# A change to a kernel

A Trainium2 kernel in raw Bass. Each change is traced through the code before it is run; then its result is given, and at the end why.

## The inputs

The reference program's inputs, by name, type and shape:

~~~text
L0_attn_x: float32 [2, 1024, 128]
L0_attn_W_q: float32 [128, 128]
L0_attn_W_k: float32 [128, 128]
L0_attn_W_v: float32 [128, 128]
L0_attn_W_o: float32 [128, 128]
L0_ffn_ln_gamma: float32 [128]
L0_ffn_ln_beta: float32 [128]
L0_ffn_fc1_q: int32 [128, 512]
L0_ffn_fc1_scales: float32 [1, 512]
L0_ffn_fc1_bias: float32 [512]
L0_ffn_fc2_q: int32 [512, 128]
L0_ffn_fc2_scales: float32 [4, 128]
L0_ffn_fc2_bias: float32 [128]
L1_attn_ln_gamma: float32 [128]
L1_attn_ln_beta: float32 [128]
L1_attn_Wq: float32 [128, 128]
L1_attn_bq: float32 [128]
L1_attn_Wk: float32 [128, 128]
L1_attn_bk: float32 [128]
L1_attn_Wv: float32 [128, 128]
L1_attn_bv: float32 [128]
L1_attn_Wo: float32 [128, 128]
L1_attn_bo: float32 [128]
L1_attn_mu: float32 [1, 1, 1, 1]
L1_ffn_w_gate: int32 [384, 128]
L1_ffn_w_up: int32 [384, 128]
L1_ffn_w_down: int32 [128, 384]
L2_attn_norm1_g: float32 [128]
L2_attn_norm1_b: float32 [128]
L2_attn_qkv_w: float32 [384, 128]
L2_attn_proj_w: float32 [128, 128]
L2_attn_proj_b: float32 [128]
L2_attn_norm2_g: float32 [128]
L2_attn_norm2_b: float32 [128]
L2_attn_fc1_w: float32 [512, 128]
L2_attn_fc1_b: float32 [512]
L2_attn_fc2_w: float32 [128, 512]
L2_attn_fc2_b: float32 [128]
L2_ffn_gate_w: float32 [16, 128]
L2_ffn_gate_bias: float32 [16]
L2_ffn_gate_proj: float32 [16, 176, 128]
L2_ffn_up_proj: float32 [16, 176, 128]
L2_ffn_down_proj: float32 [16, 128, 176]
L2_ffn_shared_gate_w: float32 [352, 128]
L2_ffn_shared_up_w: float32 [352, 128]
L2_ffn_shared_down_w: float32 [128, 352]
L3_attn_Wq: float32 [128, 128]
L3_attn_bq: float32 [128]
L3_attn_Wk: float32 [128, 128]
L3_attn_bk: float32 [128]
L3_attn_Wv: float32 [128, 128]
L3_attn_bv: float32 [128]
L3_attn_Wo: float32 [128, 128]
L3_attn_bo: float32 [128]
L3_ffn_Wr: float32 [128, 8]
L3_ffn_br: float32 [8]
L3_ffn_W1: float32 [8, 128, 512]
L3_ffn_b1: float32 [8, 512]
L3_ffn_W2: float32 [8, 512, 128]
L3_ffn_b2: float32 [8, 128]
~~~

## The kernel

This version passes the check below. Parts that the changes do not touch are left out, as marked.

~~~python
import concourse.bass as bass
from concourse import mybir
from contextlib import ExitStack
F32 = mybir.dt.float32
BF16 = mybir.dt.bfloat16
F32R = mybir.dt.float32r
I32 = mybir.dt.int32
ALU = mybir.AluOpType
ACT = mybir.ActivationFunctionType
AX = mybir.AxisListType
P = 128
D = 128
B = 2
S = 1024
TOK = B * S
NT = TOK // P
CH = 512
NC = TOK // CH
TPC = CH // P
# ... lines 20 to 24 left out
QH = S // CH
# ... lines 26 to 40 left out
NARENA = 32768
# ... lines 42 to 46 left out
RW = dict(fc2b=0, bv1=128, bo1=256, pb2=384, fc2b2=512, bkv3=640, bo3=896)
NROWS = 1024
WM = dict(q0=0, qs0=1, k0=2, ks0=3, v0=4, o0=5, q1=6, k1=7, v1=8, o1=9, q2=10, kv2=11, p2=13,
          q3=14, kv3=15, o3=17)
NW = 18
def sandwich(nc, x, w, cols, rows, rope, fc1q, fc2q, s2row, l1int, l2fc, r2w, r2b, moe2, moe2sel,
             r3w, r3b, moe3a, moe3b, consts, out):
    ctx = ExitStack()
    with ctx:
# ... lines 56 to 60 left out
        XH = sb("XH", [P, TOK])
        XN = sb("XN", [P, TOK])
        with nc.sbuf_tensor("SHARED", [P, NARENA + TOK], F32) as shared:
            pass
        ROUNDED = [(a, b, sb(f"ROUNDED{a}", [P, b - a], F32R)) for a, b in zip(PIECES, PIECES[1:])]
        ARENA, hT = shared[:, 0:NARENA], shared[:, NARENA:NARENA + TOK]
# ... lines 67 to 81 left out
        W = sb("W", [P, NW, D])
# ... lines 83 to 92 left out
        NMX, NBX = sb("NMX", [P, NT]), sb("NBX", [P, NT])
# ... lines 94 to 97 left out
        def bank(i, a=0, b=CH):
            return PS[:, i * CH + a:i * CH + b]
# ... lines 100 to 106 left out
        def chunk(buf, c):
            if isinstance(c, int):
                return buf[:, c * CH:(c + 1) * CH]
            return buf[:, bass.ds(c * CH, CH)]
# ... lines 111 to 142 left out
        v_own = sem("v_own")
# ... lines 144 to 147 left out
        k_root, pw_own = sem("k_root"), sem("pw_own")
        xn_ready = sem("xn_ready")
        xt_ready = sem("xt_ready")
        h_ready = sem("h_ready")
# ... lines 152 to 154 left out
        class Own:
# ... lines 156 to 160 left out
            def wait(self):
                self.eng.wait_ge(self.s, self.n)
            def link(self, ins):
                self.mark(ins)
                self.wait()
        class Edge:
            def __init__(self, name, slot=None, y=None, y_at=(4, 5, 6, 7), t_at=(0, 1, 0, 1), add=None,
                         inner=False, turn=True, eps2=None, keep=False, scale=1.0, bias=None, split=False,
# ... lines 169 to 171 left out
                self.scale, self.bias, self.split, self.pool_apply = scale, bias, split, pool_apply
# ... lines 173 to 175 left out
            def count(self, c, counted):
                return sum(counted(edges[n]) for n, k in ORDER[:ORDER.index((self.name, c)) + 1])
            def n_y(self, c):
                return self.count(c, lambda e: e.norm_y)
            def n_x(self, c):
                return self.count(c, lambda e: e.turn)
            def n_keep(self, c):
                return self.count(c, lambda e: e.keep)
            def n_scale(self, c):
                return self.count(c, lambda e: e.turn and not e.pool_apply)
# ... lines 186 to 201 left out
            for t in tiles(c):
                ins = dve.bn_aggr(mv[:, t, :], st[:, t * 6:t * 6 + 6])
            return ins
        def dve_y(dve, own, e, c):
            e.wait_y(dve, c)
            if e.add is not None:
                own.wait()
                own.link(dve.scalar_tensor_tensor(out=chunk(XH, c), in0=bank(e.y_at[c]), scalar=e.add,
                                                  in1=chunk(XH, c), op0=ALU.mult, op1=ALU.add))
            dve_stats(dve, own, STY, MVY[:, e.slot], e.y_tile, c).then_inc(y_var, 1)
        def dve_x(dve, own, e, c):
            if e.norm_y:
                dve.wait_ge(y_root, e.n_y(c))
                for t in tiles(c):
                    ins = dve.scalar_tensor_tensor(out=tile(X, t), in0=e.y_tile(t), scalar=RSY[:, e.slot, t:t + 1],
                                                   in1=tile(X, t), op0=ALU.mult, op1=ALU.add)
                ins.then_inc(x_sum, 1)
                dve.wait_ge(x_sum, e.n_y(c))
            elif e.inner:
                e.wait_y(dve, c)
                own.link(dve.tensor_tensor(chunk(XH, c), chunk(XH, c), bank(e.y_at[c]), ALU.add))
            else:
                dve.wait_ge(x_in[c], 16)
            if e.turn:
                dve_stats(dve, own, STX, MVX, lambda t: tile(e.stream(), t), c).then_inc(x_var, 1)
        def dve_keep(dve, own, e, c):
            dve.wait_ge(k_root, e.n_keep(NC - 1) // NC)
            for t in tiles(c):
                ins = dve.tensor_scalar(tile(XH, t), tile(X, t), MVX[:, t, 0:1], RSK[:, t:t + 1],
                                        ALU.subtract, ALU.mult)
            own.mark(ins)
        def dve_shift(dve, own, c):
            own.link(dve.tensor_tensor(SHP[:, :, :], MVY[:, :, four(c), 0].rearrange("p e t -> p t e"),
                                       RSY[:, :, four(c)].rearrange("p e t -> p t e"), ALU.mult))
            own.link(dve.tensor_reduce(out=SHT[:, four(c)], in_=SHP[:, :, :], axis=AX.X, op=ALU.add))
            x3 = chunk(X, c).rearrange("p (t d) -> p t d", d=D)
            dve.tensor_tensor(x3, x3, SHT[:, four(c)].unsqueeze(2).broadcast_to([P, TPC, D]), ALU.subtract)\
               .then_inc(x_done, 1)
        def dve_edge(dve, own, e, before=lambda c: None):
            for s in range(NC + 1):
# ... lines 242 to 245 left out
                if 0 <= s - 1 < NC:
                    dve_x(dve, own, e, s - 1)
            for c in range(NC if e.keep else 0):
                dve_keep(dve, own, e, c)
        def pool_y(own, e, c):
            pool, k = own.eng, four(c)
            pool.wait_ge(y_var, e.n_y(c))
            own.link(pool.tensor_scalar(VEY[:, k], MVY[:, e.slot, k, 1], 1.0, EPS, ALU.mult, ALU.add))
            pool.tensor_tensor(RSY[:, e.slot, k], VEY[:, k], ROOT[:, k], ALU.pow).then_inc(y_root, 1)
        def pool_x(own, e, c):
            pool, k = own.eng, four(c)
            a, b = (1.0, EPS) if e.eps2 is None else (1.0 + EPS2[e.eps2], EPS * EPS2[e.eps2])
            pool.wait_ge(x_var, e.n_x(c))
            own.mark(pool.tensor_scalar(NMX[:, k], MVX[:, k, 0], -1.0, None, ALU.mult))
            own.link(pool.tensor_scalar(VEX[:, k], MVX[:, k, 1], a, b, ALU.mult, ALU.add))
            own.link(pool.tensor_tensor(RSX[:, k], VEX[:, k], ROOT[:, k], ALU.pow))
            if e.pool_apply:
                for t in tiles(c):
                    ins = pool.tensor_scalar(tile(XN, t), tile(e.stream(), t), NMX[:, t:t + 1], RSX[:, t:t + 1],
                                             ALU.add, ALU.mult)
                ins.then_inc(xn_ready, 1)
            else:
                pool.tensor_tensor(NBX[:, k], NMX[:, k], RSX[:, k], ALU.mult).then_inc(x_scale, 1)
# ... lines 269 to 272 left out
        def pool_edge(own, e):
            for s in range(NC + 1):
                if e.norm_y and s < NC:
                    pool_y(own, e, s)
                if 0 <= s - 1 < NC:
                    pool_x(own, e, s - 1)
            if e.keep:
                pool_keep(own)
        def act_apply(act, e, c):
            act.wait_ge(x_scale, e.n_scale(c))
            for t in tiles(c):
                ins = act.activation(tile(XN, t), tile(e.stream(), t), ACT.Identity, scale=RSX[:, t:t + 1],
                                     bias=NBX[:, t:t + 1])
            ins.then_inc(xn_ready, 1)
        def act_turned(act, e, c):
            act.wait_ge(xt_ready, e.n_x(c))
            src = bank(e.t_at[c])
            if e.split:
                act.activation(chunk(XH, c), src, ACT.Copy)
                ins = act.activation(chunk(hR, c), src, ACT.Copy)
            elif e.bias is None:
                ins = act.activation(chunk(hT, c), src, ACT.Copy)
            else:
                ins = act.activation(chunk(hT, c), src, ACT.Identity, scale=e.scale, bias=e.bias)
            ins.then_inc(h_ready, 1)
# ... lines 298 to 310 left out
        def pe_turn_x(pe, e, c):
            pe.wait_ge(xn_ready, e.n_x(c))
            for t in tiles(c):
                ins = pe.transpose(bank(e.t_at[c], t % TPC * D, t % TPC * D + D), tile(XN, t), ident[:, :])
            ins.then_inc(xt_ready, 1)
        def pe_edge(pe, e, then=lambda c: None):
            for c in range(NC):
                pe_turn_x(pe, e, c)
# ... lines 319 to 321 left out
        A = {}
        def sems(L, names):
            for nm in names.split():
                A[L, nm] = sem(f"L{L}_{nm}")
        COMMON = "proj qf rope part0 res part1 part2 vt vall q_wr ld0 ld1 vg o_sb aT aTs "
# ... lines 327 to 357 left out
        def pe_values(pe, L, c, vbias):
            if vbias is not None:
                pe_bias(pe, bank(4 + c), vbias, D)
            for t in tiles(c):
                dst = PS[:, 4 * CH + t * D:4 * CH + (t + 1) * D]
                ins = pe.matmul(dst, tile(hT, t), W[:, WM[f"v{L}"], :], start=vbias is None,
# ... lines 364 to 378 left out
        def pe_qkv0(pe):
            pe_turn_x(pe, edges[0], 0)
            pe_turn_x(pe, edges[0], 1)
            pe.wait_ge(w_in, 16)
            for c in range(NC):
                if c == 0:
                    pe.wait_ge(h_ready, 1)
                elif c == 1:
                    pe_turn_x(pe, edges[0], 2)
                    pe_turn_x(pe, edges[0], 3)
                    pe.wait_ge(h_ready, NC)
                else:
                    pe.wait_ge(A[0, "qf"], 2 * (c - 1))
                for m, name in enumerate(("q0", "qs0", "k0", "ks0")):
                    ins = pe.matmul(qkv0_bank(c, m), W[:, WM[name], :], chunk(hT, c), start=True, stop=True)
# ... lines 394 to 423 left out
        def pe_qkv1(pe, e):
            for c in range(NC):
                pe_turn_x(pe, e, c)
                pe.wait_ge(h_ready, e.n_x(c))
                pe_values(pe, 1, c, RW["bv1"])
                if c:
                    pe.wait_ge(A[1, "qf"], 2 * c)
                pe.matmul(bank(2), W[:, WM["q1"], :], chunk(hT, c), start=True, stop=True)
                pe.matmul(bank(3), W[:, WM["k1"], :], chunk(hT, c), start=True, stop=True)\
                  .then_inc(A[1, "proj"], 1)
        def act_qkv1(act, c):
# ... lines 435 to 438 left out
            for m in range(2):
                act.activation(QF[m], bank(2 + m), ACT.Identity, bias=col(("bq1", "bk1")[m]))\
# ... lines 441 to 490 left out
        def pe_attention_end(pe, L, out_w, bias):
# ... lines 492 to 501 left out
            for c in range(NC):
                pe.wait_ge(A[L, "aTs"], c + 1)
                for t in tiles(c):
                    pe_y(pe, t, [(tile(hT, t), W[:, WM[out_w], :])], bias)
                if c + 2 < NC:
                    turn(c + 2)
        def pe_y(pe, t, pairs, bias, at=4 * CH, ready=None):
            dst = PS[:, at + t * D:at + (t + 1) * D]
            if bias is not None and t % TPC == 0:
                pe_bias(pe, PS[:, at + t * D:at + t * D + CH], bias, D)
            for n, (a, b) in enumerate(pairs):
                ins = pe.matmul(dst, a, b, start=bias is None and n == 0,
                                stop=n == len(pairs) - 1 and (bias is None or t % TPC == TPC - 1))
            if t % TPC == TPC - 1:
                ins.then_inc(ready or y_ready, 1)
        def act_attention_end(act, L):
            for c in range(NC):
                act.wait_ge(A[L, "aT"], c + 1)
                act.activation(chunk(hT, c), bank(c % 2), ACT.Copy).then_inc(A[L, "aTs"], 1)
# ... lines 521 to 911 left out
        HID4 = [arena(23552 + 2048 * i, 2048).rearrange("p (m n) -> p m n", n=CH) for i in range(2)]
        LI = arena(0, 1152).bitcast(I32)
        LF = arena(1152, 1152)
        L2A = arena(22720, 512)
        L2B = arena(32256, 512)
# ... lines 917 to 943 left out
        def late(eng, upto):
            for part in range(upto + 1):
                eng.wait_ge(late_in[part], 16 * N_LATE[part])
        def sp_late(sp):
            sp.wait_ge(A[1, "pv"], QH * KT * NG)
            for part, loads in enumerate((
                    ((LI, l1int),),
                    ((L2A, l2fc[:, 0:512]), (L2B, l2fc[:, 512:1024]), (arena(3328, 48), r2w), (arena(3376, H + D), r2b)),
# ... lines 952 to 954 left out
            late(sp, 2)
            last = R2 * (NC - 1)
            for part, e0, e1 in ((3, 0, 2), (4, 2, 4), (5, 4, E3)):
                k = slice(e0 * F3, e1 * F3)
                sp.wait_ge(A[5, "gm"], last + min(R2, SHARED5 - (-e1 * F3 // P)))
                if part == 5:
                    sp.wait_ge(A[5, "um"], N5)
                sp.dma_start(M3A[:, k], moe3a[:, k]).then_inc(late_in[part], 16)
                sp.wait_ge(A[5, "um"], last + min(R2, SHARED5 - (-(18880 - 17984 + e1 * F3) // P)))
                if part == 4:
                    sp.wait_ge(A[5, "um"], N5)
                    sp.dma_start(SEL3, r3w.bitcast(BF16)).then_inc(late_in[part], 16)
                sp.dma_start(M3B[:, k], moe3b[:, k]).then_inc(late_in[part], 16)
            for part in (3, 4, 5):
                sp.wait_ge(late_in[part], 16 * N_LATE[part])
        YB = {n: NC * n for n in range(9)}
        def ffn_sems(n):
            for nm in ("f_w", "f_mm", "f_act"):
# ... lines 973 to 996 stand in the diff
            for m in range(4):
                act.wait_ge(A[n, "f_mm"], 4 * c + m + 1)
                act.activation(hid[c % 2][:, m, :], bank(2 + m % 2), func, bias=bias(m),
                               scale=scale(m) if scale else 1.0).then_inc(A[n, "f_act"], 1)
        def dve_dequant0(dve):
            dve.wait_ge(f0_in, 48)
            dve.tensor_scalar(FW1, FQ1, 128.0, None, ALU.subtract)
            dve.scalar_tensor_tensor(out=FW2, in0=FQ2, scalar=128.0, in1=FS2, op0=ALU.subtract,
                                     op1=ALU.mult).then_inc(A[1, "f_w"], 1)
        for nm in ("w", "mm", "sg", "mul"):
            A[3, nm] = sem(f"S3_{nm}")
        M3 = 3
        HID3 = [work(1536 * i, 1536).rearrange("p (m n) -> p m n", n=CH) for i in range(2)]
        SG3 = [work(3072 + 512 * i, 512) for i in range(2)]
        def pe_glu(pe, e):
            def down(c):
                pe.wait_ge(A[3, "mul"], M3 * c + M3)
                for i in range(TPC):
                    pe_y(pe, TPC * c + i, [(HID3[c % 2][:, m, i * P:i * P + P],
                                            LF[:, 768 + m * D:768 + m * D + D]) for m in range(M3)], None)
            for c in range(NC):
                pe_turn_x(pe, e, c)
                if c == 0:
                    pe.wait_ge(A[3, "w"], 1)
                pe.wait_ge(h_ready, e.n_x(c))
                for m in range(M3):
# ... lines 1023 to 1025 left out
                    pe.matmul(bank(2), LF[:, m * P:m * P + P], chunk(hT, c), start=True, stop=True)\
# ... lines 1027 to 1029 left out
                    pe.matmul(bank(3), LF[:, 384 + m * P:384 + m * P + P], chunk(hT, c),
                              start=True, stop=True).then_inc(A[3, "mm"], 1)
                if c:
                    down(c - 1)
            down(NC - 1)
# ... lines 1035 to 1044 left out
                dve.wait_ge(A[3, "mm"], 2 * n + 2)
                if m == 0 and c >= 2:
                    dve.wait_ge(y_ready, YB[3] + c - 1)
                dve.tensor_tensor(HID3[c % 2][:, m, :], SG3[n % 2], bank(3), ALU.mult)\
                   .then_inc(A[3, "mul"], 1)
        NJ = 3 * NC
        T1 = [work(512 * i, 512) for i in range(2)]
        T2 = [work(1024 + 512 * i, 512) for i in range(2)]
        QFT = work(2048, TOK)
        KF = work(4096, TOK)
        VF = work(6144, NT * 130).rearrange("p (t e) -> p t e", e=130)
        KVB = [work(8224 + 144 * i, 144) for i in range(2)]
        RD = work(8512, 32)
        for nm in ("mm", "exp", "feat", "kv", "kvb", "l_mm", "o", "aT", "aTs", "pj"):
            A[4, nm] = sem(f"S4_{nm}")
        for nm in ("mm", "exp", "vf", "feat", "kv", "kvb", "aT", "aTs"):
            A[6, nm] = sem(f"S6_{nm}")
        def job_bank(c, i):
# ... lines 1063 to 1069 stand in the diff
                if c == 0:
# ... lines 1071 to 1077 stand in the diff
                    for k in range(2 if i else 0):
                        t = TPC * c + 2 * (i - 1) + k
                        ins = pe.matmul(job_bank(c, i)[:, k * 256:k * 256 + 256], tile(hT, t),
                                        W[:, WM["kv2"]:WM["kv2"] + 2, :].rearrange("p a b -> p (a b)"),
                                        start=True, stop=True)
                    ins.then_inc(A[4, "mm"], 1)
            def kv(b):
                pe.wait_ge(A[4, "feat"], 3 * QH * (b + 1))
                for k in range(KT):
                    t = b * KT + k
                    ins = pe.matmul(bank(4 + 2 * b, 0, D + 1), tile(KF, t), VF[:, t, 0:D + 1],
                                    start=k == 0, stop=k == KT - 1)
                ins.then_inc(A[4, "kv"], 1)
# ... lines 1091 to 1097 stand in the diff
                                        KVB[c // QH], start=True, stop=True)
                    ins.then_inc(A[4, "l_mm"], 1)
            def turn(c):
                pe.wait_ge(A[4, "o"], 2 * c + 2)
                for t in tiles(c):
                    ins = pe.transpose(bank(c % 2, t % TPC * D, t % TPC * D + D), tile(XN, t), ident[:, :])
                ins.then_inc(A[4, "aT"], 1)
            def project(c):
# ... lines 1106 to 1129 stand in the diff
                src, t1 = job_bank(c, i), T1[j % 2]
                act.wait_ge(A[4, "mm"], j + 1)
                if i:
                    t = TPC * c + 2 * (i - 1)
                    act.activation(VF[:, t:t + 2, 0:D], pair_view(src, 1), ACT.Copy)
                    src, t1 = pair_view(src, 0), pair_view(t1, 0)
                if j >= 2:
                    act.wait_ge(A[4, "feat"], j - 1)
                act.activation(t1, src, ACT.Exp).then_inc(A[4, "exp"], 1)
        def dve_linear(dve, own, c):
            for i in range(3):
                j = 3 * c + i
                src, t1, t2 = job_bank(c, i), T1[j % 2], T2[j % 2]
                dst = chunk(QFT, c)
                if i:
                    at = c * CH + (i - 1) * 256
                    dst = KF[:, at:at + 256].rearrange("p (t e) -> p t e", t=2)
                    src, t1, t2 = pair_view(src, 0), pair_view(t1, 0), pair_view(t2, 0)
                dve.wait_ge(A[4, "exp"], j + 1)
# ... lines 1149 to 1156 stand in the diff
            dve.tensor_scalar(KVB[b][:, D:D + H], HEADM, bank(4 + 2 * b, D, D + 1), None, ALU.mult)\
               .then_inc(A[4, "kvb"], 1)
        def act_linear_norm(act):
            for c in range(NC):
                act.wait_ge(A[4, "aT"], c + 1)
                act.activation(chunk(hT, c), bank(c % 2), ACT.Copy).then_inc(A[4, "aTs"], 1)
        def dve_linear_norm(dve, own, c):
            r = RD.rearrange("p (t h) -> p t h", t=2)
            for i in range(2 * c, 2 * c + 2):
                dve.wait_ge(A[4, "l_mm"], i + 1)
                v = bank(2 + i % 2).rearrange("p (t e) -> p t e", t=2)
                if i:
                    dve.wait_ge(A[4, "o"], i)
                own.link(dve.tensor_scalar(r, v[:, :, D:D + H], 1e-6, None, ALU.add))
                own.link(dve.reciprocal(r, r))
                dve.tensor_tensor(XN[:, i * 256:i * 256 + 256].rearrange("p (t h d) -> p t h d", t=2, h=H),
                                  v[:, :, 0:D].rearrange("p t (h d) -> p t h d", h=H),
# ... lines 1174 to 1183 left out
        def pe_lin_features(pe, c, part):
            if part == 0:
                pe.wait_ge(h_ready, edges[6].n_x(c))
                if c:
                    pe.wait_ge(A[6, "vf"], 2 * c)
                pe.matmul(bank(6), W[:, WM["q3"], :], chunk(hT, c), start=True, stop=True).then_inc(A[6, "mm"], 1)
            else:
                pe.wait_ge(A[6, "exp"], 3 * c + 1)
            kv = W[:, WM["kv3"]:WM["kv3"] + 2, :].rearrange("p a b -> p (a b)")
            pe_bias(pe, bank(7 - part), RW["bkv3"], 2 * D)
            for k in range(2):
                t = TPC * c + 2 * part + k
                ins = pe.matmul(bank(7 - part, k * 256, k * 256 + 256), tile(hT, t), kv, start=False, stop=k == 1)
            ins.then_inc(A[6, "mm"], 1)
        def act_lin_features(act, c, part):
            if part == 0:
                act.wait_ge(A[6, "mm"], 3 * c + 1)
                if c:
                    act.wait_ge(A[6, "feat"], 3 * c)
                act.activation(TA6[0], bank(6), ACT.Exp, bias=col("bq3"))
                act.activation(TA6[1], bank(6), ACT.Relu, bias=col("bq3")).then_inc(A[6, "exp"], 1)
# ... lines 1205 to 1207 left out
            if part:
                act.wait_ge(A[6, "feat"], 3 * c + 1)
            act.activation(t1, src[:, :, 0:D], ACT.Exp)
            act.activation(t2, src[:, :, 0:D], ACT.Relu).then_inc(A[6, "exp"], 1)
            if c == 2 and part == 0:
                act.wait_ge(A[6, "kv"], 1)
            t = TPC * c % KT + 2 * part
            act.activation(VF6[:, t:t + 2, :], src[:, :, D:2 * D], ACT.Copy).then_inc(A[6, "vf"], 1)
        def dve_lin_features(dve, c, part):
            b = c % QH
            if part == 0:
# ... lines 1219 to 1221 left out
                dve.scalar_tensor_tensor(out=QF6[:, b * CH:b * CH + CH], in0=TA6[0], scalar=1.0, in1=TA6[1],
                                         op0=ALU.min, op1=ALU.add).then_inc(A[6, "feat"], 1)
# ... lines 1224 to 1226 left out
            dve.scalar_tensor_tensor(out=KF6[:, at:at + 256], in0=t1, scalar=1.0, in1=t2,
                                     op0=ALU.min, op1=ALU.add).then_inc(A[6, "feat"], 1)
        def pe_lin_kv(pe, b):
            pe.wait_ge(A[6, "feat"], 6 * b + 6)
# ... lines 1231 to 1233 left out
            ins.then_inc(A[6, "kv"], 1)
        def dve_lin_kv(dve, b):
            dve.wait_ge(A[6, "kv"], b + 1)
# ... lines 1237 to 1245 left out
        def pe_lin_proj(pe, b):
            for c in range(QH * b, QH * b + QH):
                pe.wait_ge(A[6, "aTs"], c + 1)
                for t in tiles(c):
                    pe_y(pe, t, [(tile(hT, t), W[:, WM["o3"], :])], RW["bo3"], at=(6 + c % QH - c) * CH)
        def act_lin_out(act, b):
            for c in range(QH * b, QH * b + QH):
                act.wait_ge(A[6, "aT"], c + 1)
                act.activation(chunk(hT, c), bank(6 + c % QH), ACT.Copy).then_inc(A[6, "aTs"], 1)
        def dve_top_k(dve, own, vals, e, k, sel, best, tmp, nt=NT):
# ... lines 1256 to 1280 left out
        for n in (5, 7):
            for nm in ("lg", "sc", "sc2", "cw", "cwT", "cwTs") if n == 7 else ("lg", "sc", "cw", "cwT", "cwTs"):
                A[n, nm] = sem(f"S{n}_{nm}")
# ... lines 1284 to 1288 left out
        def pe_logits(pe, c):
            pe.wait_ge(h_ready, edges[5].n_x(c))
# ... lines 1291 to 1309 left out
        def dve_clear5(dve, own):
# ... lines 1311 to 1314 left out
            own.wait()
# ... lines 1316 to 1357 left out
        def dve_route5_c(dve, own, b):
            own.wait()
# ... lines 1360 to 1370 left out
        def dve_route5_d(dve, own, b):
            own.wait()
# ... lines 1373 to 1377 left out
        for nm in ("htl", "w", "w_own", "gm", "um", "sg", "t", "p", "hi", "h", "dm", "ot"):
            A[5, nm] = sem(f"S5_{nm}")
        HL5 = [work_rounded(512 * i, 512) for i in range(2)]
        TM5 = [work(1024 + 512 * i, 512) for i in range(2)]
        HD5 = [work_rounded(2048 + 512 * i, 512) for i in range(2)]
        OT5 = work(3072, TOK)
        spare = KS_ALL[:, :, :, :].rearrange("p a b n -> p (a b n)").bitcast(F32)
        PR5 = [spare[:, CH * i:CH * i + CH] for i in range(2)]
        SG5 = [spare[:, CH * (2 + i):CH * (3 + i)] for i in range(2)]
        for nm in ("htl", "w", "w_own"):
            A[7, nm] = sem(f"S7_{nm}")
        def pool_split_weights(pool, stage, n, raw, hi, rest):
            pool.tensor_copy(hi, raw).then_inc(A[stage, "w_own"], 1)
            pool.wait_ge(A[stage, "w_own"], n + 1)
            pool.tensor_tensor(rest, raw, hi.bitcast(F32), ALU.subtract).then_inc(A[stage, "w"], 1)
        RP = 5
        ORDER5 = [22, 23, 24] + list(range(22))
# ... lines 1395 to 1401 stand in the diff
            return (R2 - SHARED5) * c + max(0, r - SHARED5)
        def pool_split5(pool, m, k):
            raw, hi, rest = dict(g=(MG, MGH, MGL), u=(MU, MUH, MUL), d=(MD, MDH, MDL))[m]
            at = slice(k * RP * P, (k + 1) * RP * P)
            pool_split_weights(pool, 5, W5[m, k], raw[:, at], hi[:, at], rest[:, at])
        def pe_split5(pe, c, r, names):
            k = ORDER5[r] // RP
            if c == 0 and (r == 0 or ORDER5[r - 1] // RP != k):
                pe.wait_ge(A[5, "w"], max(W5[m, k] for m in names) + 1)
        def pool_rest_of_h(pool, n, c):
            pool.wait_ge(h_ready, edges[n].n_x(c))
            pool.tensor_tensor(chunk(HTL[n], c), chunk(XH, c), chunk(hR, c).bitcast(F32), ALU.subtract)\
                .then_inc(A[n, "htl"], 1)
        def pe_parts(pe, dst, w, x, start, stop):
            pe.matmul(dst, w[0], x[0], start=start, stop=False)
            pe.matmul(dst, w[0], x[1], start=False, stop=False)
            return pe.matmul(dst, w[1], x[0], start=False, stop=stop)
# ... lines 1419 to 1424 left out
        def pe_moe5(pe):
            def down(i):
                c, r = divmod(i, R2)
                pe.wait_ge(A[5, "h"], i + 1)
                pe_split5(pe, c, r, "d")
                if r == 0 and c:
                    pe.wait_ge(A[5, "ot"], c)
                k = slice(ORDER5[r] * D, ORDER5[r] * D + D)
                pe_parts(pe, bank(5), (MDH[:, k], MDL[:, k]), (HD5[i % 2], HL5[i % 2]),
                         r == 0, r == R2 - 1).then_inc(A[5, "dm"], 1)
            for i in range(N5):
                c, r = divmod(i, R2)
                x = (chunk(hR, c), chunk(HTL[5], c))
# ... lines 1438 to 1447 left out
                if r >= SHARED5:
# ... lines 1449 to 1452 left out
                    ins = pe.matmul(bank(4), SEL2[:, k], chunk(CWT, c), start=True, stop=True)
                ins.then_inc(A[5, "um"], 1)
                if i >= 2:
                    down(i - 2)
                pe_beside_moe5(pe, c, r)
            down(N5 - 2)
            down(N5 - 1)
        def pe_beside_moe5(pe, c, r):
# ... lines 1461 to 1464 left out
            if c and r == (9 if c == 3 else 4):
                if c == 3:
                    pe.wait_ge(A[7, "lgs"], 2)
                elif c == 2:
                    pe.wait_ge(A[6, "vf"], 2)
                pe_turn_y(pe, edges[6], c - 1, OT5, A[5, "ot"], c)
            if c and r == (17 if c == 3 else 9):
                pe_turn_x(pe, edges[6], c - 1)
# ... lines 1473 to 1482 left out
            if c == 3 and r == 4:
                pe_turn_x(pe, edges[7], 0)
            if c == 3 and r == 5:
                pe_turn_x(pe, edges[7], 1)
# ... lines 1487 to 1492 left out
        def act_moe5(act):
# ... lines 1494 to 1498 left out
            def out(c):
                act.wait_ge(A[5, "dm"], R2 * c + R2)
                act.activation(chunk(OT5, c), bank(5), ACT.Copy).then_inc(A[5, "ot"], 1)
            for i in range(N5):
# ... lines 1503 to 1506 left out
                elif i >= 2:
# ... lines 1508 to 1563 left out
        def dve_beside_moe5(dve, own, c, r):
# ... lines 1565 to 1574 left out
            if c and r == (12 if c == 3 else 6):
                dve_x(dve, own, edges[6], c - 1)
# ... lines 1577 to 1585 left out
            if c == 3 and r == 0:
                dve_x(dve, own, edges[7], 0)
            if c == 3 and r == 1:
                dve_x(dve, own, edges[7], 1)
# ... lines 1590 to 1598 left out
        def pool_from_moe5(pool, pw):
            pool_y(pw, edges[6], 0)
            pool_x(pw, edges[6], 0)
            pool_y(pw, edges[6], 1)
            pool_x(pw, edges[6], 1)
            for c in range(2):
                pool_y(pw, edges[7], c)
            for c in range(2):
                pool_x(pw, edges[7], c)
            pool_y(pw, edges[6], 2)
            pool_x(pw, edges[6], 2)
# ... lines 1610 to 1614 left out
            pool_y(pw, edges[6], 3)
            pool_x(pw, edges[6], 3)
# ... lines 1617 to 1622 left out
            for c in range(2, 4):
                pool_y(pw, edges[7], c)
            for c in range(2, 4):
                pool_x(pw, edges[7], c)
            for c in range(2, 4):
                pool_rest_of_h(pool, 7, c)
            for c in range(NC):
                pool_y(pw, edges["end"], c)
# ... lines 1631 to 1634 left out
        for nm in ("hm", "ge", "hi", "lo", "w2", "wr", "ye", "ca", "cb", "cc", "acc", "lgs"):
# ... lines 1636 to 1652 left out
        def pe_logits7(pe, c):
            pe.wait_ge(h_ready, edges[7].n_x(c))
# ... lines 1655 to 1700 left out
        def pe_moe7(pe):
            pe.wait_ge(A[7, "cwTs"], 1)
            pe_turn_y(pe, edges[6], 3, OT5, A[5, "ot"], NC)
            def second(i):
# ... lines 1705 to 1713 left out
                pe_parts(pe, bank(3 + n % 2), (M3BH[:, at], M3BL[:, at]), (HG7[i % RING7], HL7[i % RING7]),
                         k == 0, k == 3).then_inc(A[7, "w2"], 1)
            def spread(n):
# ... lines 1717 to 1723 left out
                pe.matmul(bank(5), SEL3[:, e * P:e * P + P], chunk(CWT, c), start=True, stop=True)\
                  .then_inc(A[7, "wr"], 1)
            for i in range(N7 + 8):
                c, m = divmod(i, M7)
                if i < N7:
# ... lines 1729 to 1735 left out
                    pe_parts(pe, bank(i % 3), (M3AH[:, at], M3AL[:, at]), (chunk(hR, c), chunk(HTL[7], c)),
# ... lines 1737 to 1743 left out
        def pe_beside_moe7(pe, c, m):
# ... lines 1745 to 1748 left out
            if c == 0 and m == 10:
                pe.wait_ge(A[6, "vf"], 5)
                pe_turn_x(pe, edges[6], 3)
# ... lines 1752 to 1761 left out
            if c == 1 and m == 9:
                pe_turn_x(pe, edges[7], 2)
            if c == 1 and m == 10:
                pe_turn_x(pe, edges[7], 3)
# ... lines 1766 to 1778 left out
        def act_moe7(act):
            for i in range(N7 + 5):
                c, m = divmod(i, M7)
                if i < N7:
# ... lines 1783 to 1785 left out
                    act.activation(GE7[i % RING7], bank(i % 3), ACT.Gelu, bias=col("eb1", m)).then_inc(A[7, "ge"], 1)
                if 1 <= i < N7 + 1:
                    n = i - 1
                    act.wait_ge(A[7, "ge"], n + 1)
                    if n >= RING7:
                        act.wait_ge(A[7, "w2"], n - RING7 + 1)
                    act.activation(HG7[n % RING7], GE7[n % RING7], ACT.Copy).then_inc(A[7, "hi"], 1)
                if i % 4 == 0 and 8 <= i:
                    n = (i - 8) // 4
                    act.wait_ge(A[7, "w2"], 4 * n + 4)
                    if n >= 2:
                        act.wait_ge(A[7, "cb"], n - 1)
                    act.activation(YE7[n % 2], bank(3 + n % 2), ACT.Identity, bias=col("eb2", n % E3))\
# ... lines 1799 to 1823 left out
        def dve_moe7(dve, own):
            dve_y(dve, own, edges[6], 3)
            dve_x(dve, own, edges[6], 3)
            def station(n, k):
# ... lines 1828 to 1833 left out
                elif k == 1:
# ... lines 1835 to 1839 left out
                elif k == 2:
# ... lines 1841 to 1844 left out
                    dst = chunk(ACC7, c) if e == 0 else CC7
                    dve.tensor_tensor(dst, CB7, bank(5), ALU.mult).then_inc(A[7, "cc"], 1)
                elif e:
                    dve.wait_ge(A[7, "cc"], n + 1)
                    dve.tensor_tensor(chunk(ACC7, c), chunk(ACC7, c), CC7, ALU.add).then_inc(A[7, "acc"], 1)
            for i in range(N7 + 9):
                c, m = divmod(i, M7)
                if i < N7:
                    dve.wait_ge(A[7, "hi"], i + 1)
                    if i >= RING7:
                        dve.wait_ge(A[7, "w2"], i - RING7 + 1)
# ... lines 1856 to 1861 left out
        def dve_end(dve, own, c):
            dve_y(dve, own, edges["end"], c)
            dve_x(dve, own, edges["end"], c)
            dve_shift(dve, own, c)
        def dve_beside_moe7(dve, own, c, m):
# ... lines 1867 to 1879 left out
            if c == 1 and m == 3:
                dve_x(dve, own, edges[7], 2)
            if c == 1 and m == 5:
                dve_x(dve, own, edges[7], 3)
# ... lines 1884 to 1894 left out
            if c == 2 and m == 18:
                dve_x(dve, own, edges["end"], 0)
# ... lines 1897 to 1899 left out
            if c == 2 and m == 22:
                dve_x(dve, own, edges["end"], 1)
# ... lines 1902 to 1904 left out
            if c == 3 and m == 18:
                dve_x(dve, own, edges["end"], 2)
                dve_shift(dve, own, 2)
        edges = {0: Edge(0, t_at=(0, 1, 2, 3)),
                 1: Edge(1, 0, y_ready, eps2=1, keep=True, scale=col("g0"), bias=col("b0")),
                 2: Edge(2, 1, y_ready, add=0.5, eps2=2, scale=col("g1"), bias=col("bb1")),
                 3: Edge(3, 2, y_ready),
                 4: Edge(4, 3, y_ready, eps2=1, keep=True, scale=col("g2a"), bias=col("b2a")),
                 "4b": Edge("4b", None, A[4, "pj"], inner=True, scale=col("g2b"), bias=col("b2b")),
# ... lines 1914 to 1917 left out
        def turned(n):
            return edges[n].n_x(NC - 1)
# ... lines 1920 to 1922 left out
        def _(sp):
# ... lines 1924 to 1946 left out
        def _(pool):
# ... lines 1948 to 1950 left out
            pw = Own(pool, pw_own)
            pw.mark(pool.memset(ROOT[:, :], -0.5))
# ... lines 1953 to 1955 left out
                                   base=0, pattern=[[-1, P]], channel_multiplier=1).then_inc(cbase, 1)
            for par in range(2):
                pool.memset(Vg[par][:, :, :, HD:VC], 0.0).then_inc(p_own, 1)
                pool.wait_ge(p_own, 3 + par)
                ins = pool.memset(Vg[par][:, :, :, HD:HD + 1], 1.0)
            ins.then_inc(p_own, 1)
            pool.wait_ge(p_own, 5)
            pool_edge(pw, edges[0])
            split(pool, 0)
            pool.wait_ge(A[0, "vall"], NC)
            pool_bias_rows(pw)
            pool_attend0(pool)
            pool.wait_ge(A[0, "vg"], NG)
            pool_fill1(pool)
            pool_edge(pw, edges[1])
            pool_edge(pw, edges[2])
            pool.wait_ge(A[1, "vall"], NC)
# ... lines 1973 to 1987 stand in the diff
        @block.tensor
        def _(pe):
            pe.wait_ge(cbase, NBASE)
            pe_qkv0(pe)
            pe_attend0(pe)
            pe_attention_end(pe, 0, "o0", None)
            pe.wait_ge(A[1, "f_w"], 1)
            pe.wait_ge(cbase, NBASE + 1)
            pe_ffn(pe, 1, edges[1], FW1, FW2, HID0, RW["fc2b"])
            pe_qkv1(pe, edges[2])
            pe.wait_ge(A[1, "qf"], 2 * NC)
            pe.wait_ge(A[1, "vall"], NC)
            pe.wait_ge(A[1, "ld0"], LD)
# ... lines 2001 to 2008 stand in the diff
                pe_logits(pe, QH * b)
                pe_logits(pe, QH * b + 1)
            late(pe, 2)
            pe.wait_ge(A[5, "sc"], B)
            pe_moe5(pe)
            pe_moe7(pe)
        @block.scalar
        def _(act):
            act_edge(act, edges[0])
            act.wait_ge(c_in, 48)
            act_split(act, 0, 0)
            act_stack0(act)
            act_split(act, 0, 1)
            for c in range(NC):
                act_values(act, 0, c)
            act_attend0(act)
            act_attention_end(act, 0)
# ... lines 2026 to 2033 left out
            act_rolled(act, edges["4b"], lambda c: act_ffn(act, 4, c, HID4, ACT.Gelu, None,
# ... lines 2035 to 2048 left out
        def _(dve):
# ... lines 2050 to 2055 left out
            dve.wait_ge(c_in, 48)
            dve_mu_rows(dve, own)
            dve_attend0(dve)
            dve_edge(dve, own, edges[1])
            dve_edge(dve, own, edges[2])
            for c in range(NC):
                dve_qkv1(dve, c)
            dve_gated(dve)
            dve.wait_ge(late_in[0], 16 * N_LATE[0])
            dve.tensor_scalar(LF, LI, 1.0 / 127.0, None, ALU.mult).then_inc(A[3, "w"], 1)
            dve_edge(dve, own, edges[3])
            dve_glu(dve, 0)
            dve.memset(VF[:, :, D:D + 1], 1.0)
            late(dve, 1)
            e4 = edges[4]
            for c in range(NC):
                if c + 1 < NC:
                    dve_glu(dve, c + 1)
# ... lines 2074 to 2092 stand in the diff
            dve_route5_a(dve, own, 0)
            dve_route5_b(dve, own, 0)
            dve_route5_c(dve, own, 0)
            dve_route5_d(dve, own, 0)
            dve_moe5(dve, own)
            dve_moe7(dve, own)
_OUTS = [((B, S, D), "float32")]
def layout(inputs):
    import numpy as np
    f = {k: np.ascontiguousarray(v) for k, v in inputs.items()}
    swap = np.arange(D) ^ 1
    T = lambda a: a.T
    w = [T(f["L0_attn_W_q"]), T(f["L0_attn_W_q"][swap]), T(f["L0_attn_W_k"]), T(f["L0_attn_W_k"][swap]),
         T(f["L0_attn_W_v"]), T(f["L0_attn_W_o"]),
         T(f["L1_attn_Wq"]), T(f["L1_attn_Wk"]), T(f["L1_attn_Wv"]), T(f["L1_attn_Wo"]),
         T(f["L2_attn_qkv_w"][0:128]), T(f["L2_attn_qkv_w"][128:256]), T(f["L2_attn_qkv_w"][256:384]),
         T(f["L2_attn_proj_w"]),
# ... lines 2110 to 2151 left out
    down = rows_of(f["L2_ffn_down_proj"].transpose(0, 2, 1), T(f["L2_ffn_shared_down_w"]))
    moe2 = np.stack([T(rows_of(f["L2_ffn_gate_proj"], f["L2_ffn_shared_gate_w"])),
                     T(rows_of(f["L2_ffn_up_proj"], f["L2_ffn_shared_up_w"])), tiles(down)])
# ... lines 2155 to 2188 left out
~~~

## The check

Each version is built for the chip and then run in the instruction-level simulator with its race detector on. The run must end, and the outputs must be finite and agree with the reference within bounds. A version can fail by a data race, a semaphore race, a deadlock, NaN or inf, wrong values, a read of memory that it has not written, or a refusal by the build. The simulator fills memory that was never written with NaN and refuses most reads of bytes that still belong to an earlier tile.

## Change 1, to the kernel above

~~~diff
--- before.py
+++ after.py
@@ -973,24 +973,26 @@
                 A[n, nm] = sem(f"S{n}_{nm}")
         ffn_sems(1)
         ffn_sems(4)
+        def pe_ffn_up(pe, n, e, w1, c):
+            pe_turn_x(pe, e, c)
+            pe.wait_ge(h_ready, e.n_x(c))
+            for u in range(4 * c, 4 * c + 4):
+                if u >= 2:
+                    pe.wait_ge(A[n, "f_act"], u - 1)
+                m = u % 4
+                pe.matmul(bank(2 + u % 2), w1[:, m * P:m * P + P], chunk(hT, c), start=True, stop=True)\
+                  .then_inc(A[n, "f_mm"], 1)
+        def pe_ffn_down(pe, n, w2, hid, bias, c):
+            pe.wait_ge(A[n, "f_act"], 4 * c + 4)
+            for i in range(TPC):
+                pe_y(pe, TPC * c + i, [(hid[c % 2][:, m, i * P:i * P + P], w2[:, m * D:m * D + D])
+                                       for m in range(4)], bias)
         def pe_ffn(pe, n, e, w1, w2, hid, bias):
-            def down(c):
-                pe.wait_ge(A[n, "f_act"], 4 * c + 4)
-                for i in range(TPC):
-                    pe_y(pe, TPC * c + i, [(hid[c % 2][:, m, i * P:i * P + P], w2[:, m * D:m * D + D])
-                                           for m in range(4)], bias)
             for c in range(NC):
-                pe_turn_x(pe, e, c)
-                pe.wait_ge(h_ready, e.n_x(c))
-                for u in range(4 * c, 4 * c + 4):
-                    if u >= 2:
-                        pe.wait_ge(A[n, "f_act"], u - 1)
-                    m = u % 4
-                    pe.matmul(bank(2 + u % 2), w1[:, m * P:m * P + P], chunk(hT, c), start=True, stop=True)\
-                      .then_inc(A[n, "f_mm"], 1)
+                pe_ffn_up(pe, n, e, w1, c)
                 if c:
-                    down(c - 1)
-            down(NC - 1)
+                    pe_ffn_down(pe, n, w2, hid, bias, c - 1)
+            pe_ffn_down(pe, n, w2, hid, bias, NC - 1)
         def act_ffn(act, n, c, hid, func, scale, bias):
             if c >= 2:
                 act.wait_ge(y_ready, YB[n] + c - 1)
@@ -1063,7 +1065,7 @@
             return bank(2 + (3 * c + i) % 2)
         def pair_view(v, half):
             return v.rearrange("p (t e) -> p t e", t=2)[:, :, half * D:half * D + D]
-        def pe_linear(pe, e):
+        def pe_linear(pe, e, e_ffn):
             def jobs(c):
                 pe_turn_x(pe, e, c)
                 pe.wait_ge(h_ready, e.n_x(c))
@@ -1071,7 +1073,9 @@
                     late(pe, 1)
                 for i in range(3):
                     j = 3 * c + i
-                    if j >= 2:
+                    if c == NC - 1 and i < 2:
+                        pe.wait_ge(A[4, "o"], 4 - i)
+                    elif j >= 2:
                         pe.wait_ge(A[4, "feat"], j - 1)
                     if i == 0:
                         ins = pe.matmul(job_bank(c, i), W[:, WM["q2"], :], chunk(hT, c), start=True, stop=True)
@@ -1091,7 +1095,11 @@
             def out(c):
                 pe.wait_ge(A[4, "kvb"], c // QH + 1)
                 for i in range(2 * c, 2 * c + 2):
-                    if i >= 2:
+                    if i in (0, 1):
+                        pe.wait_ge(A[4, "feat"], 9 - i)
+                    elif i in (4, 5):
+                        pe.wait_ge(A[4, "feat"], NJ - 5 + i)
+                    else:
                         pe.wait_ge(A[4, "o"], i - 1)
                     for k in range(2):
                         ins = pe.matmul(bank(2 + i % 2, k * 256, k * 256 + D + H), tile(QFT, 2 * i + k),
@@ -1106,24 +1114,30 @@
                 pe.wait_ge(A[4, "aTs"], c + 1)
                 for t in tiles(c):
                     pe_y(pe, t, [(tile(hT, t), W[:, WM["p2"], :])], RW["pb2"], ready=A[4, "pj"])
-            for c in range(QH + 1):
-                jobs(c)
+            jobs(0)
+            jobs(1)
             kv(0)
-            jobs(QH + 1)
-            pe.wait_ge(A[4, "feat"], NJ)
+            jobs(2)
             out(0)
             out(1)
-            kv(1)
+            jobs(3)
             turn(0)
             turn(1)
+            kv(1)
             project(0)
             project(1)
             out(2)
             out(3)
             turn(2)
             turn(3)
+            pe.wait_ge(A[4, "aTs"], 3)
+            pe_ffn_up(pe, 4, e_ffn, L2A, 0)
             project(2)
             project(3)
+            for c in range(1, NC):
+                pe_ffn_up(pe, 4, e_ffn, L2A, c)
+                pe_ffn_down(pe, 4, L2B, HID4, RW["fc2b2"], c - 1)
+            pe_ffn_down(pe, 4, L2B, HID4, RW["fc2b2"], NC - 1)
         def act_linear(act, c):
             for i in range(3):
                 j = 3 * c + i
@@ -1149,8 +1163,6 @@
                 own.link(dve.tensor_scalar(t2, t1, 1.0, None, ALU.min))
                 dve.scalar_tensor_tensor(out=dst, in0=src, scalar=1.0, in1=t2, op0=ALU.add, op1=ALU.max)\
                    .then_inc(A[4, "feat"], 1)
-            if c == QH:
-                dve_kv_blocks(dve, 0)
         def dve_kv_blocks(dve, b):
             dve.wait_ge(A[4, "kv"], b + 1)
             dve.tensor_tensor(KVB[b][:, 0:D], bank(4 + 2 * b, 0, D), BLOCKM, ALU.mult)
@@ -1395,7 +1407,6 @@
         SHARED5 = 3
         SPLITS5 = [("g", 4), ("u", 4), ("d", 4), ("g", 0), ("u", 0), ("d", 0), ("g", 1), ("u", 1), ("d", 1),
                    ("g", 2), ("u", 2), ("d", 2), ("g", 3), ("u", 3), ("d", 3)]
-        EARLY5 = 11
         W5 = {piece: n for n, piece in enumerate(SPLITS5)}
         def weighted(i):
             c, r = divmod(i, R2)
@@ -1973,15 +1984,28 @@
             pool_values1(pool)
             pool_edge(pw, edges[3])
             pool_edge(pw, edges[4])
+            late(pool, 2)
+            pieces = iter(SPLITS5)
+            def pool_splits(count):
+                for _ in range(count):
+                    pool_split5(pool, *next(pieces))
+            pool_splits(2)
             pool_edge(pw, edges["4b"])
-            late(pool, 2)
-            for m, k in SPLITS5[0:EARLY5]:
-                pool_split5(pool, m, k)
-            pool_edge(pw, edges[5])
+            pool_splits(6)
+            pool_y(pw, edges[5], 0)
+            pool_splits(3)
+            pool_y(pw, edges[5], 1)
+            pool_splits(1)
+            pool_x(pw, edges[5], 0)
+            pool_splits(1)
+            pool_y(pw, edges[5], 2)
+            pool_x(pw, edges[5], 1)
+            pool_y(pw, edges[5], 3)
+            pool_x(pw, edges[5], 2)
+            pool_x(pw, edges[5], 3)
             pool_rest_of_h(pool, 5, 0)
             pool.wait_ge(A[5, "cw"], 1)
-            for m, k in SPLITS5[EARLY5:]:
-                pool_split5(pool, m, k)
+            pool_splits(2)
             for c in range(1, NC):
                 pool_rest_of_h(pool, 5, c)
             pool_from_moe5(pool, pw)
@@ -2001,8 +2025,7 @@
             pe_gated(pe)
             pe_attention_end(pe, 1, "o1", RW["bo1"])
             pe_glu(pe, edges[3])
-            pe_linear(pe, edges[4])
-            pe_ffn(pe, 4, edges["4b"], L2A, L2B, HID4, RW["fc2b2"])
+            pe_linear(pe, edges[4], edges["4b"])
             for b in range(B):
                 pe_turn_x(pe, edges[5], QH * b)
                 pe_turn_x(pe, edges[5], QH * b + 1)
@@ -2074,19 +2097,25 @@
                 dve_y(dve, own, e4, c)
                 if c:
                     dve_x(dve, own, e4, c - 1)
+            dve_linear(dve, own, 0)
             dve_x(dve, own, e4, NC - 1)
-            for c in range(NC):
-                dve_linear(dve, own, c)
-            for c in range(NC):
-                dve_keep(dve, own, e4, c)
+            dve_linear(dve, own, 1)
+            dve_kv_blocks(dve, 0)
+            dve_linear(dve, own, 2)
             dve_linear_norm(dve, own, 0)
             dve_linear_norm(dve, own, 1)
+            dve_linear(dve, own, 3)
+            dve_keep(dve, own, e4, 0)
+            dve_keep(dve, own, e4, 1)
             dve_kv_blocks(dve, 1)
+            dve_x(dve, own, edges["4b"], 0)
+            dve_x(dve, own, edges["4b"], 1)
             dve_linear_norm(dve, own, 2)
-            dve_x(dve, own, edges["4b"], 0)
             dve_linear_norm(dve, own, 3)
-            for c in range(1, NC):
-                dve_x(dve, own, edges["4b"], c)
+            dve_keep(dve, own, e4, 2)
+            dve_keep(dve, own, e4, 3)
+            dve_x(dve, own, edges["4b"], 2)
+            dve_x(dve, own, edges["4b"], 3)
             dve_clear5(dve, own)
             dve_edge(dve, own, edges[5])
             late(dve, 2)
~~~

### Trace

1. Diff in order.
 - `pe_ffn` is split into `pe_ffn_up` (turn, banks 2/3, `f_mm`) and `pe_ffn_down` (banks 4..7).
 - `pe_linear` gains `e_ffn`. Jobs 9 and 10 now wait on `A[4,"o"]`.
 - `out` waits on `feat` for i=0,1,4,5.
 - The PE order changes: `out(0)`, `out(1)` come before `jobs(3)`, `turn(0)` and `turn(1)` come before `kv(1)`, and FFN up 0 comes before `project(2)`.
 - `dve_kv_blocks(0)` leaves `dve_linear`, and `EARLY5` is removed.
 - Pool: `late(pool, 2)` and two splits move ahead of edge 4b. Thirteen splits now precede the `cw` wait, against eleven before.
 - The PE call site is merged.
 - DVE: linear, norm, keep, kv_blocks and x(4b) are interleaved anew. The buffers are XH, XN, MVX and KVB.

2. The FFN split. The loop bodies are the same. For n=1 the order stays up(c), down(c-1), final down(3). Nothing differs there.

3. Do banks 2/3 stay protected in `pe_linear`? Job j uses bank 2+j%2.
 - Jobs 0..8 keep `feat >= j-1`.
 - `out` i=0 (bank 2) waits feat 9, so job 8 has been read. i=1 (bank 3) waits feat 8, so job 7 has been read.
 - i=2 and i=3 wait o 1 and o 2.
 - Job 9 (bank 3) waits `o >= 4`, so i=3 has been read. Job 10 (bank 2) waits `o >= 3`, so i=2 has been read. Job 11 waits feat 10, which is job 9.
 - i=4 waits 12-5+4=11 (job 10, bank 2). i=5 waits 12 (job 11, bank 3). i=6 and i=7 wait o 5 and o 6.
 - FFN up u=0,1 have no `f_act` wait, but `turn(3)` waited `o >= 8`. Each reuse has its wait.

4. Banks 0/1.
 - `turn(0)` overwrites the turn of chunk 2, and `jobs(2)` waited `h_ready`. `turn(1)` is covered by `jobs(3)`.
 - `turn(2)` and `turn(3)` follow aTs 1 and 2, waited in `project(0)` and `project(1)`.
 - The 4b turn of chunk 0 (bank 0) has `pe.wait_ge(A[4, "aTs"], 3)`. Chunk 1 (bank 1) follows aTs 4 in `project(3)`.

5. Banks 4..7.
 - `project(0)` overwrites the kv(0) bank 4. aTs 1 descends from `l_mm`, which follows `kvb >= 1`.
 - `project(2)` overwrites bank 6 after `out(2)` waited `kvb >= 2`.
 - `down(0)` writes bank 4 after up(1), whose `h_ready` means x(4b,0) has read the bank. The later downs run the same way.

6. XN and hT.
 - `dve_linear_norm(0)` writes XN chunk 0 after `l_mm`, which is after PE turned that chunk in `jobs(0)`. Chunks 2 and 3 are normalised after `jobs(3)`.
 - hT chunk c is rewritten by `act_linear_norm` after aT c+1, by which time all jobs have finished on PE (matmuls complete in order, as the Trainium skill's TensorE page states).

7. Can the new order deadlock?
 - DVE runs linear 0, x(e4,3), linear 1, kv_blocks 0, linear 2, norm 0, norm 1, linear 3. PE runs kv(0), jobs 2, out 0, out 1, jobs 3. Job 9 needs o 4 from norm 1, which precedes linear 3.
 - Then come keep 0,1 (`k_root` from Pool, already reachable), kv_blocks 1 (kv(1) after `turn(0)` and `turn(1)`), and x(4b,0), x(4b,1) (pj 1, 2 from `project(0)`, `project(1)`, before `out(2)`).
 - Up(0) on PE needs `f_act >= 2` before `project(2)`. ACT needs only 4b chunks 0 and 1 if `act_rolled` applies one chunk ahead. That body and the ACT order around `act_linear` are left out, so this stays unproved, though no printed line contradicts it.

8. Pool. The split sequence keeps its order, so the `W5` numbers hold. The edge 5 order stays y0, y1, x0, y2, x1, y3, x2, x3. The addresses of MG, MGH and MGL are left out. Whether the earlier splits overlap linear buffers or routing scratch cannot be read off.

9. New neighbours on DVE. `dve_keep` writes XH tiles and ends `own.mark(ins)`, with no wait. The `inner` branch of `dve_x` does `e.wait_y(dve, c)` and then `own.link(dve.tensor_tensor(chunk(XH, c), chunk(XH, c), bank(...), ALU.add))`. `link` marks and waits after the instruction, so the read of XH comes before that wait. What proves keep finished?
 - Old code: keep 0..3, then `dve_linear_norm(0)`, whose first `own.link` waits for a count that includes the keep marks. Every later x(4b) read was covered.
 - New code, chunk 0: keep 0, keep 1, `dve_kv_blocks(dve, 1)`, x(4b,0). `dve_kv_blocks` takes no `own`. Its wait `kv >= 2` descends from feat 12, issued before keep. `pj >= 1` descends from aTs 1, aT 1 and o 2, all before keep.

10. Chunks 1 to 3. For chunk 1, the link inside x(4b,0) waits for a count above both keep marks, so it is covered. For chunk 2, `dve_keep(2)`, `dve_keep(3)`, `dve_x(4b, 2)` stand directly in a row. `pj >= 3` comes from `project(2)` behind aTs 3 and up(0), none of which depends on keep(2). The read of XH chunk 2 has no wait either. Chunk 3 is covered by the link in x(4b,2).

11. Could DVE program order suffice? The Trainium skill's VectorE page says the DRAIN does not make a same-engine read-after-write safe: a read of a tile's tail written by the previous op came back stale without a semaphore. It also says one intervening DVE op removed the staleness in measurement, so wrong values need not appear. The order is still not carried by any semaphore. The kernel itself treats this pair as needing one: `dve_y` with `e.add` calls `own.wait()` before it touches XH, after edge 1's keep.

12. MVX. keep c reads MVX before x(4b,c) rewrites it, and the link in x precedes the statistics. `k_root` covers Pool's earlier reads.

13. Weighing. Bank and semaphore counts hold. The hidden Pool addresses and ACT order are open but show no contradiction. The fault found on every schedule is the missing `own` wait between keep and the in-place add, first at XH chunk 0 and again at chunk 2. The race detector is expected to report this unordered write and read of XH.

Verdict before the run: it fails with a data race (chance of passing: 13 in 100).

### Result

The version failed with a data race.

~~~text
RaceCondition: Single-core race (core 0)
READ(XH) without proper synchronization with prior op WRITE(XH) which is DVE instruction #964, but this READ is only synchronized with DVE instructions through #963.
Prior Instruction I-15522 : DVE TensorScalarPtr wait:S[k_root]>=2 out=[dt.float32@XH_set:[[2048, 128], [1, 128]]] in=[dt.float32@X_set:[[2048, 128], [1, 128]], dt.float32@MVX_set:[[32, 128], [1, 1]], dt.float32@RSK_set:[[16, 128], [1, 1]]] op0=AluOpType.subtract reverse0=False op1=AluOpType.mult reverse1=False apply_transpose=False is_tensor_scalar_addr=False is_scalar_tensor_tensor=False is_tensor_tensor_scan=False negate_second_output=False 
Current Instruction I-15535 : DVE TensorTensor wait:S[S4_pj]>=1 out=[dt.float32@XH_set:[[2048, 128], [1, 512]]] in=[dt.float32@XH_set:[[2048, 128], [1, 512]], dt.float32@PS_set+2048:[[4096, 128], [1, 512]]] op=AluOpType.add  update:S[v_own]++1
~~~

## Trying a fix

Step 9 found this: I-15522 is keep 0 writing XH after `k_root` >= 2; I-15535 is `dve_x` of edge "4b", chunk 0, behind `S4_pj` >= 1 alone. The repair must wait for keep's mark before the add; the `inner` branch also covers step 10's chunk 2.

~~~diff
--- before.py
+++ after.py
@@ -220,4 +220,5 @@
             elif e.inner:
                 e.wait_y(dve, c)
+                own.wait()
                 own.link(dve.tensor_tensor(chunk(XH, c), chunk(XH, c), bank(e.y_at[c]), ALU.add))
             else:
~~~

Every `inner` add now waits for the full `own` count, keep's mark included, so XH chunks 0 and 2 are ordered. All counted marks come earlier on the same engine, so the wait adds no deadlock and changes no count. What remains is what the first race may have hidden: the left-out ACT order around up(0) before `project(2)`, and the addresses that the earlier Pool splits write. Neither is contradicted by a printed line, so a pass is likelier than not. Chance of passing: 79 in 100.

The patched version passed the check.

The run confirms that the added `own.wait()` cures the fault and that the check finds no second one; the patched version was not run on a chip. At chunk 0 the wait also covers keep 1, and at chunk 2 keep 3, slightly more than those adds need; the new interleaving stays whole. An `own.wait()` in the DVE body after each of the two pairs of keeps, before the `dve_x` call that follows, would order the same reads; that form was not run.

## Why change 1 failed

The deciding rule shows in the message: the checker does not count DVE program order as synchronisation, so a write that is only marked stays unordered until a wait or an explicit drain covers its completion. Before the change the keeps preceded `dve_linear_norm(dve, own, 0)`, whose `own.link` waits covered their marks before any add of edge "4b".

On a chip (not run), harm is unlikely. The Trainium skill's VectorE page measured stale same-engine reads between consecutive ops, and one intervening DVE op removed them; here at least four stand between each keep and its reader. That is a measurement, not a guarantee.

The trace in hindsight. The forecast of a data race was right, and for the right cause. Step 9 decided it: it asked what proves keep finished, and traced `kv >= 2` and `pj >= 1` back to events before the keeps. Step 10's second gap, chunk 2, is not named by the message; the patched version covers it because its wait sits in `dve_x`. Step 7 (ACT order, `act_rolled`) and step 8 (Pool addresses) rested on left-out lines. The patched version settles both for the check, since it adds only that wait.

To carry over. When Vector work is moved in a raw kernel with manual semaphores, list the completion waits that lay between each marked write and its next reader on the same engine, and check that a wait that covers the write's completion still precedes the read; a link that waits after its own instruction does not protect that instruction's inputs.
